# A change to a kernel

A Trainium2 kernel in raw Bass. Each change is traced through the code before it is run; then its result is given, and at the end why.

## The inputs

From the reference program:

~~~python
kernel_name = 'mk_prb_d1_jaxref_r2_24aaca'
_drawn_inputs = setup_inputs
def setup_inputs(seed: int=0):
    np.random.seed(seed)
    _w = jnp.asarray
    def _L0_attn_setup():
        import jax, jax.numpy as jnp
        import numpy as np
        EMB = 512
        HEADS = 16
        HEAD_DIM = EMB // HEADS
        key = jax.random.key(seed)
        ks = jax.random.split(key, 5)
        B, N = (2, 1024)
        x = jax.random.normal(ks[0], (B, N, EMB), dtype=jnp.float32)
        lim_qkv = 1.0 / np.sqrt(EMB)
        qkv_w = jax.random.uniform(ks[1], (3 * EMB, EMB), minval=-lim_qkv, maxval=lim_qkv, dtype=jnp.float32)
        qkv_b = jax.random.uniform(ks[2], (3 * EMB,), minval=-lim_qkv, maxval=lim_qkv, dtype=jnp.float32)
        proj_w = jax.random.uniform(ks[3], (EMB, EMB), minval=-lim_qkv, maxval=lim_qkv, dtype=jnp.float32)
        proj_b = jax.random.uniform(ks[4], (EMB,), minval=-lim_qkv, maxval=lim_qkv, dtype=jnp.float32)
        return {'x': x, 'qkv_w': qkv_w, 'qkv_b': qkv_b, 'proj_w': proj_w, 'proj_b': proj_b}
    _L0_attn_in = _L0_attn_setup()
    def _L0_ffn_setup():
        import jax, jax.numpy as jnp
        import numpy as np
        TOP_K = 2
        key = jax.random.key(seed)
        ks = jax.random.split(key, 6)
        B, S, D, E = (8, 2048, 512, 8)
        s = 1.0 / np.sqrt(D)
        return {'x': jax.random.normal(ks[0], (B, S, D), dtype=jnp.float32), 'Wr': jax.random.normal(ks[1], (D, E), dtype=jnp.float32) * s, 'br': jnp.zeros((E,), dtype=jnp.float32), 'W1': jax.random.normal(ks[2], (E, D, D), dtype=jnp.float32) * s, 'b1': jnp.zeros((E, D), dtype=jnp.float32), 'W2': jax.random.normal(ks[3], (E, D, D), dtype=jnp.float32) * s, 'b2': jnp.zeros((E, D), dtype=jnp.float32)}
    _L0_ffn_in = _L0_ffn_setup()
    _d = {'L0_attn_x': _L0_attn_in['x'], 'L0_attn_qkv_w': _L0_attn_in['qkv_w'], 'L0_attn_qkv_b': _L0_attn_in['qkv_b'], 'L0_attn_proj_w': _L0_attn_in['proj_w'], 'L0_attn_proj_b': _L0_attn_in['proj_b'], 'L0_ffn_Wr': _L0_ffn_in['Wr'], 'L0_ffn_br': _L0_ffn_in['br'], 'L0_ffn_W1': _L0_ffn_in['W1'], 'L0_ffn_b1': _L0_ffn_in['b1'], 'L0_ffn_W2': _L0_ffn_in['W2'], 'L0_ffn_b2': _L0_ffn_in['b2']}
    _x0 = _d['L0_attn_x']
    _d['L0_attn_x'] = jax.random.normal(jax.random.fold_in(jax.random.key(seed), 1), (4, 2048, 512), dtype=_x0.dtype)
    del _x0
    return _d
def setup_inputs(seed=0):
    import zlib
    import numpy as np
    out = dict(_drawn_inputs(seed))
    spreads = {'L0_ffn_br': (0.0, 0.1), 'L0_ffn_b1': (0.0, 0.1), 'L0_ffn_b2': (0.0, 0.1)}
    factors = {'L0_attn_qkv_w': 3.531, 'L0_attn_qkv_b': 4.175, 'L0_attn_proj_b': 3.037}
    for name, (base, spread) in spreads.items():
        noise = np.random.default_rng([zlib.crc32(name.encode()), seed]).standard_normal(out[name].shape)
        drawn = base * np.exp(spread * noise) if base else spread * noise
        out[name] = jnp.asarray(drawn.astype(out[name].dtype))
    for name, factor in factors.items():
        out[name] = (out[name] * factor).astype(out[name].dtype)
    return out
~~~

## The kernel

This version passes the check below. Parts that the changes do not touch are left out, as marked.

~~~python
# ... lines 1 to 5 stand in the diff
U32 = mybir.dt.uint32
ALU = mybir.AluOpType
ACT = mybir.ActivationFunctionType
AX = mybir.AxisListType
P = 128
B, N, C = 4, 2048, 512
H, D = 16, 32
E = 8
EPS = 1e-5
SCALE = float(D) ** -0.5
CC = C // P
TOK = 512
NCH = N // TOK
TT = TOK // P
HQ = H // 4
NQ = B * HQ
# ... lines 22 to 28 stand in the diff
    PER = {k: ORDER.count(k) for k in ("qk", "v", "h", "t")}
    ctx = ExitStack()
    with ctx:
        def sb(name, shape, dt):
# ... lines 33 to 40 stand in the diff
        xt = sb("xt", [P, TT, C], F32)
        xnT_hi = sb("xnT_hi", [P, 2, CC, TOK], F32R)
        xnT_lo = sb("xnT_lo", [P, 2, CC, TOK], F32R)
        h_f = sb("h_f", [P, 2, TOK], F32)
        h_hi = sb("h_hi", [P, 2, TOK], F32R)
        h_lo = sb("h_lo", [P, 2, TOK], F32R)
        qk_hi = sb("qk_hi", [P, 2, TOK], F32R)
        qk_lo = sb("qk_lo", [P, 2, TOK], F32R)
# ... lines 49 to 51 left out
        v_bias = sb("v_bias", [P, C], F32)
        p_bias = sb("p_bias", [P, C], F32)
# ... lines 54 to 60 stand in the diff
        var_sum = sb("var_sum", [P, TT], F32)
        var_eps = sb("var_eps", [P, TT], F32)
# ... lines 63 to 65 left out
        x0T = sb("x0T", [P, CC, B], F32)
        wr_sb = sb("wr_sb", [P, CC, E], F32)
        br_sb = sb("br_sb", [B, E], F32)
        score = sb("score", [B, E], F32)
        top = sb("top", [B, E], F32)
        top_i = sb("top_i", [B, E], U32)
# ... lines 72 to 78 stand in the diff
        flat_ld = [sem(f"flat_ld{i}") for i in range(3)]
        w_hi_done, w_lo_done = sem("w_hi_done"), sem("w_lo_done")
        x_ld = [sem(f"x_ld{i}") for i in range(TT)]
        ln_step, var_summed, var_ready, rstd_done, ln_done = sem("ln_step"), sem("var_summed"), sem("var_ready"), sem("rstd_done"), sem("ln_done")
        ready = {k: sem(f"{k}_ready") for k in ("qk", "v", "h", "t")}
        t_hi, t_lo = sem("t_hi"), sem("t_lo")
        qk_hi_done, qk_lo_done = sem("qk_hi_done"), sem("qk_lo_done")
        v_done, gelu_done, h_hi_done, h_lo_done, h_used = (
            sem(n) for n in ("v_done", "gelu_done", "h_hi_done", "h_lo_done", "h_used"))
        emptied = {"qk": qk_lo_done, "v": v_done, "h": gelu_done, "t": t_lo}
        o_ready, y_added, y_done = sem("o_ready"), sem("y_added"), sem("y_done")
        qk_st = [sem(f"qk_st{i}") for i in range(2)]
        v_st = [sem(f"v_st{i}") for i in range(2)]
        y_st = [sem(f"y_st{i}") for i in range(2)]
        res_ld = [sem(f"res_ld{i}") for i in range(2)]
        b1_ld, bias_half, bias_done = sem("b1_ld"), sem("bias_half"), sem("bias_done")
        NPRE = CC * NW // WP
        NEXP = 2 * 2 * CC * C // WP
# ... lines 97 to 103 stand in the diff
            if last and at >= (NCH - 1) * len(ORDER) and ORDER[at % len(ORDER)] == "t":
                at -= 4
            kind = ORDER[at % len(ORDER)]
            count = (at // len(ORDER)) * PER[kind] + ORDER[: at % len(ORDER) + 1].count(kind)
            if kind == "t":
                return emptied[kind], since(b * NCH * PER[kind], count + TT)
            return emptied[kind], since(b * NCH * PER[kind], count)
        def used_hidden(b, i, j):
            if j == 1:
                return o_ready, b * NCH * TT + i * TT
# ... lines 114 to 121 stand in the diff
                sp.dma_start(x0_sb, x0).then_inc(x0_ld, 16)
                for t in range(TT):
                    sp.dma_start(xt[:, t, :], x[t * P:(t + 1) * P, :]).then_inc(x_ld[t], 16)
                sp.dma_start(wr_sb[:, :, :], wr.rearrange("(c p) e -> p c e", p=P)).then_inc(const_ld, 16)
                sp.dma_start(br_sb[:, :], br.partition_broadcast(B)).then_inc(const_ld, 16)
                sp.dma_start(qk_bias[:, :], qk_bT).then_inc(const_ld, 16)
                for k in range(NPRE):
                    if k == NPRE - 1:
                        sp.wait_ge(w_lo_done, 2)
                    c, part = divmod(k * WP, NW)
                    left = min(WP, NW - part)
                    sp.dma_start(pre_place[k][:, 0:left], wqkvT[c * P:(c + 1) * P, part:part + left]).then_inc(pre_ld[k], 16)
                    if left < WP:
                        sp.dma_start(pre_place[k][:, left:WP], wqkvT[(c + 1) * P:(c + 2) * P, 0:WP - left]).then_inc(pre_ld[k], 16)
# ... lines 136 to 139 left out
                sp.dma_start(top_row[0:1, :].rearrange("p (b e) -> p b e", e=E), top_i[:, :]).then_inc(row_ld, 16)
                for t in range(TT):
                    sp.wait_ge(ready["t"], t + 1)
                    sp.dma_start(xt[:, t, :], x[TOK + t * P:TOK + (t + 1) * P, :]).then_inc(x_ld[t], 16)
                sp.wait_ge(row_ld, 16)
                def picked(b):
                    return [sp.value_load(top_row[0:1, bass.ds(b * E + e, 1)], min_val=0, max_val=E - 1) for e in range(2)]
                def load_piece(b, pick, m):
                    e, mat, c2 = m // 4, m // 2 % 2, m % 2
                    sp.wait_ge(w_lo_done, b * NEXP + NPRE + m - 1)
                    src = (w1, w2)[mat][bass.ds(pick[e], 1), c2 * 2 * P:(c2 + 1) * 2 * P, :]
                    sp.dma_start(stage[:, m % 2, :].rearrange("p (c n) -> p c n", n=C),
# ... lines 152 to 157 stand in the diff
                    for e in range(2):
                        sp.dma_start(b1_sb[:, e, :], b1T[bass.ds(pick[e], 1), :, :].rearrange("a p c -> (a p) c")).then_inc(b1_ld, 16)
                    sp.wait_ge(y_added, b * NCH * TT)
                    for e in range(2):
                        sp.dma_start(x_res[:, e, :], b2[bass.ds(pick[e], 1), :].rearrange("a n -> (a n)").partition_broadcast(P)).then_inc(res_ld[e], 16)
                    for i in range(NCH):
                        tok = b * N + i * TOK
                        for m in range(8):
                            hi_d, lo_d = ((qh_d, ql_d), (kh_d, kl_d))[m // 4]
                            dst = slice(i * TOK, (i + 1) * TOK)
                            sp.wait_ge(qk_lo_done, b * NCH * 8 + i * 8 + m + 1)
                            sp.dma_start(hi_d[bass.ds(b * HQ + m % 4, 1), :, dst].rearrange("a p n -> (a p) n"),
                                         qk_hi[:, m % 2, :].bitcast(F32)).then_inc(qk_st[m % 2], 16)
                            sp.dma_start(lo_d[bass.ds(b * HQ + m % 4, 1), :, dst].rearrange("a p n -> (a p) n"),
                                         qk_lo[:, m % 2, :].bitcast(F32)).then_inc(qk_st[m % 2], 16)
                            if i == 0 and m < NEXP - 2:
                                load_piece(b, pick, m + 2)
                        for t in range(TT):
# ... lines 176 to 181 stand in the diff
                            load_piece(b + 1, next_pick, 1)
                        if not (last and i >= NCH - 2):
                            for t in range(TT):
                                sp.wait_ge(ready["t"], b * NCH * TT + i * TT + TT + t + 1)
                                sp.dma_start(xt[:, t, :], x[bass.ds(tok + 2 * TOK + t * P, P), :]).then_inc(x_ld[t], 16)
                        for t in range(TT):
                            if i == 0 and t < 2:
                                sp.wait_ge(bias_half, b + 1)
                            else:
                                sp.wait_ge(y_added, b * NCH * TT + i * TT + t - 1)
# ... lines 192 to 207 left out
            def _(pool):
                pool.memset(ident[:, :], 0.0).then_inc(zeroed, 1)
                pool.wait_ge(zeroed, 1)
                pool.affine_select(out=ident[:, :], in_=ident[:, :], compare_op=ALU.not_equal, fill=1.0, base=0,
                                   pattern=[[-1, P]], channel_multiplier=1).then_inc(ident_ok, 1)
# ... lines 213 to 216 left out
                pool.memset(minus_half[:, :], -0.5).then_inc(zeroed, 1)
                pool.wait_ge(zeroed, 2)
                inverse_deviation(B, 1, 1)
                inverse_deviation(P, TT, 2)
                def turn(b, last):
                    for i in range(NCH):
                        if not (last and i == NCH - 1):
                            inverse_deviation(P, TT, b * NCH + i + 3)
                        for j in range(8):
                            n = i * 8 + j
                            pool.wait_ge(h_hi_done, b * NCH * 8 + n + 1)
# ... lines 228 to 233 stand in the diff
                                pool.wait_ge(bias_done, b + 1)
                            pool.wait_ge(y_added, b * NCH * TT + n + 1)
# ... lines 236 to 241 left out
            def _(act):
                def transposed_hi(b, n, s, t):
                    act.wait_ge(ready["t"], b * NCH * TT + n + 1)
                    act.activation(xnT_hi[:, s, :, t * P:(t + 1) * P],
                                   rot[bank_of_t(n)][:, :].rearrange("p (c n) -> p c n", n=P), ACT.Copy).then_inc(t_hi, 1)
# ... lines 247 to 254 left out
                def turn(b, last):
                    for i in range(NCH):
                        for m in range(8):
                            n = i * 8 + m
                            act.wait_ge(ready["qk"], b * NCH * 8 + n + 1)
                            if n == 0:
                                act.wait_ge(const_ld, 80)
                            act.wait_ge(qk_st[m % 2], since(b * NCH * 4 * 32, (n // 2) * 32))
                            act.activation(qk_hi[:, m % 2, :], rot[m % 4][:, :], ACT.Identity,
                                           bias=qk_bias[:, m:m + 1]).then_inc(qk_hi_done, 1)
                            if i == 0:
                                before = dmas(1) + dmas(NPRE - 1) if m % 2 else dmas(0)
                                act.wait_ge(stage_ld[m % 2], 16 * before + 16 * (NEXP // 2 * b + m // 2 + 1))
                                act.wait_ge(o_ready, b * NCH * TT)
                                act.activation(we_flat[0][:, m * WP:(m + 1) * WP], stage[:, m % 2, :], ACT.Copy,
                                               scale=0.5 if m // 2 % 2 else 1.0).then_inc(w_hi_done, 1)
                        for j in range(8):
                            n = i * 8 + j
                            if n == 0:
# ... lines 274 to 280 stand in the diff
                turn(0, False)
                with act.Fori(1, B - 1) as b:
# ... lines 283 to 285 left out
            def _(dve):
                dve.wait_ge(x0_ld, 16)
                def combine(rows, cols, stepped, count):
                    r, c = slice(0, rows), slice(0, cols)
# ... lines 290 to 319 left out
                def transposed_lo(b, n, s, t):
                    dve.wait_ge(t_hi, b * NCH * TT + n + 1)
# ... lines 322 to 327 stand in the diff
                for t in range(TT):
                    norm_apply(0, 0, t)
                for k in range(NPRE):
# ... lines 331 to 334 left out
                    dve.tensor_tensor(wq_flat[1][:, k * WP:(k + 1) * WP], pre_place[k],
                                      wq_flat[0][:, k * WP:(k + 1) * WP].bitcast(F32), ALU.subtract).then_inc(w_lo_done, 1)
                    if k == 2:
                        dve.wait_ge(x0_sc, 1)
                        dve.wait_ge(const_ld, 80)
                        dve.tensor_tensor(score[:, :], acc[0][0:B, 0:E], br_sb[:, :], ALU.add).then_inc(x0_step, 1)
# ... lines 341 to 344 left out
                def turn(b, last):
                    for i in range(NCH):
# ... lines 347 to 367 left out
                        for t in range(TT):
                            n = i * TT + t
                            dve.wait_ge(ready["v"], b * NCH * TT + n + 1)
                            dve.wait_ge(v_st[t % 2], since(b * NCH * TT // 2 * 16, (n // 2) * 16))
                            dve.tensor_tensor(v_out[:, t % 2, :], rot[t % 4][:, :], v_bias[:, :], ALU.add).then_inc(v_done, 1)
                        if i == 0:
                            for e in range(2):
                                dve.wait_ge(res_ld[e], b * (NCH * TT // 2 + 1) * 16 + 16)
                            dve.wait_ge(y_done, b * NCH * TT)
                            dve.tensor_tensor(y_bias[:, :], x_res[:, 0, :], x_res[:, 1, :], ALU.add).then_inc(bias_half, 1)
# ... lines 378 to 390 stand in the diff
                            dve.wait_ge(res_ld[t % 2], b * (NCH * TT // 2 + 1) * 16 + (n // 2 + 2) * 16)
                            dve.wait_ge(y_st[t % 2], since(b * NCH * TT // 2 * 16, (n // 2) * 16))
                            dve.tensor_tensor(y_out[:, t % 2, :], acc[t][:, :], x_res[:, t % 2, :], ALU.add).then_inc(y_added, 1)
# ... lines 394 to 398 left out
            def _(pe):
                pe.wait_ge(ident_ok, 1)
# ... lines 401 to 405 left out
                def transpose_tile(b, n, t):
# ... lines 407 to 409 left out
                    op.then_inc(ready["t"], 1)
                def split_product(out, pairs, start, stop):
                    for k, ((lh, ll), (rh, rl)) in enumerate(pairs):
                        pe.matmul(out, lh, rh, start=start and k == 0, stop=False)
                        pe.matmul(out, lh, rl, start=False, stop=False)
                        op = pe.matmul(out, ll, rh, start=False, stop=stop and k == len(pairs) - 1)
                    return op
                for t in range(TT):
                    transpose_tile(0, t, t)
                pe.wait_ge(const_ld, 80)
                for c in range(CC):
# ... lines 421 to 426 stand in the diff
                        pe.wait_ge(t_hi, b * NCH * TT + (i + 1) * TT)
                        pe.wait_ge(t_lo, b * NCH * TT + (i + 1) * TT)
# ... lines 429 to 431 left out
                        for m in range(8):
                            if m > 0:
                                pe.wait_ge(*used_bank(b, i, u, last))
                            cols = slice(m * P, (m + 1) * P)
                            split_product(rot[u % 4][:, :], [((wq_hi[:, c, cols], wq_lo[:, c, cols]), (xnT_hi[:, s, c, :], xnT_lo[:, s, c, :]))
                                                             for c in range(CC)], True, True).then_inc(ready["qk"], 1)
                            u += 1
                        for t in range(TT):
                            pe.wait_ge(*used_bank(b, i, u, last))
                            rows = slice(t * P, (t + 1) * P)
# ... lines 442 to 447 stand in the diff
                                    pe.wait_ge(w_lo_done, b * NEXP + NPRE + (j // 4 + 1) * 4)
                                pe.wait_ge(*used_bank(b, i, u, last))
                                e, cols = j // 4, slice(j % 4 * P, (j % 4 + 1) * P)
                                split_product(rot[u % 4][:, :], [((we_hi[:, e, 0, c, cols], we_lo[:, e, 0, c, cols]), (xnT_hi[:, s, c, :], xnT_lo[:, s, c, :]))
                                                                 for c in range(CC)], True, True).then_inc(ready["h"], 1)
# ... lines 453 to 458 left out
                            if j > 0:
                                k = j - 1
                                pe.wait_ge(h_hi_done, b * NCH * 8 + i * 8 + k + 1)
                                pe.wait_ge(h_lo_done, b * NCH * 8 + i * 8 + k + 1)
                                for t in range(TT):
                                    if k == 0:
                                        pe.wait_ge(y_added, since(b * NCH * TT, i * TT + t + 1 - TT))
                                    rows = slice(t * P, (t + 1) * P)
                                    op = split_product(acc[t][:, :], [((h_hi[:, k % 2, rows], h_lo[:, k % 2, rows]),
                                                                       (we_hi[:, k // 4, 1, k % 4, :], we_lo[:, k // 4, 1, k % 4, :]))],
                                                       k == 0, k == 7)
                                    if k == 7:
                                        op.then_inc(o_ready, 1)
                                if k < 7:
                                    op.then_inc(h_used, 1)
                turn(0, False)
# ... lines 475 to 481 stand in the diff
    NP = KT // 2
    QR = 4 * TOK // P
    SLOTS = 7
    AHEAD = 6
# ... lines 486 to 495 left out
    ctx = ExitStack()
    with ctx:
        def sb(name, shape, dt):
# ... lines 499 to 513 stand in the diff
        o_inv = sb("o_inv", [P, TOK], F32)
        sum_t = sb("sum_t", [P, QR], F32)
        inv_t = sb("inv_t", [P, QR], F32)
        st_ps = [ctx.enter_context(nc.psum_tensor(f"st_ps{i}", [P, TOK], F32)) for i in range(SB)]
# ... lines 518 to 532 stand in the diff
        TURNS = NQ // 2
        SK = 4 * KT
        STEPS = ["USUSUSUVSSUSUUSUS", "USUSUSUVSSUSUUSUS", "USUSUSUVZSSUSUUSUS", "USUSUSUVZSSUSUUSUS",
                 "USUSUSUVSSUSUUSUS", "USUSUSUVSSUSUUSUS", "USUSUSUVTSSUSUUSUS", "USUSUSUVZSSUSUUSUS"]
        FIRST = sum(s.count("U") for s in STEPS[AHEAD:])
        PARTS_AT = [at for _, _, _, at in PARTS]
        FILLS = [(j, i, step) for j in range(NP) for i, step in enumerate(STEPS[j]) if step in "UTZ"]
        PLACE = {(j, i): p for p, (j, i, _) in enumerate(FILLS)}
        PLACES = -(-len(FILLS) // RING) * RING
        TURNED = [p for p, (_, _, step) in enumerate(FILLS) if step == "T"][0]
        UNIT_PLACE = [p for p, (j, _, step) in enumerate(FILLS) if step == "U" and j >= AHEAD]
# ... lines 544 to 583 left out
        with nc.Block() as block:
            @block.sync
            def _(sp):
# ... lines 587 to 592 left out
                def load_query_part(it, qc, part):
                    src = (qh_d, ql_d, qh_d)[part]
                    sp.dma_start(q_x[qc][part * D:(part + 1) * D, :, :].bitcast(F32),
                                 src[it, :, qc * TOK:(qc + 1) * TOK].rearrange("(h d) n -> d h n", d=D)).then_inc(q_ld[qc], 16)
                def load_queries(it, qc):
                    for part in range(3):
                        load_query_part(it, qc, part)
# ... lines 600 to 603 left out
                def spread_sums(read):
                    sp.wait_ge(bank_read, read)
                    sp.dma_start(sum_t[:, :], sum_raw[0:P:D, :]).then_inc(sum_ld, 16)
                def store_inverse(count):
                    sp.wait_ge(inv_done, count)
                    sp.dma_start(inv_d.rearrange("h (r n) -> (h r) n", n=QR), inv_t[:, :]).then_inc(inv_st, 16)
                def spread_inverse(count):
# ... lines 611 to 613 left out
                    for h in range(4):
                        sp.dma_start(o_inv[h * D:(h + 1) * D, :], inv_d[h, :].partition_broadcast(D)).then_inc(inv_ld, 16)
                def store_group(turn0, it, qc, count):
                    dst = o_d[it, :, qc * TOK:(qc + 1) * TOK]
# ... lines 618 to 628 stand in the diff
                load_shift(1, 0)
                def turn(L, first, last):
                    for g in range(G):
                        u, qc = g // QC, g % QC
                        it, more = L * 2 + u, not (last and u == 1)
                        def load(part, score):
                            if part < 4 and more:
                                sp.wait_ge(st_ready, L * G * SK + g * SK + score)
                                if qc < 3:
                                    load_keys(it + 1, 1 - u, (4 * qc + part) // 3, (4 * qc + part) % 3)
# ... lines 639 to 661 left out
                        if not (first and g == 0):
                            store_group(L, it - 1 if qc == 0 else it, (qc - 1) % QC, L * G + g)
# ... lines 664 to 668 left out
                store_inverse(NQ * QC)
                spread_inverse(NQ * QC)
                store_group(0, NQ - 1, QC - 1, NQ * QC)
# ... lines 672 to 687 stand in the diff
                    pool.tensor_tensor(o_inv[:, :], o_raw[:, :], o_inv[:, :], ALU.mult).then_inc(o_done, 1)
                def pair(at, i, slot):
# ... lines 690 to 766 left out
            def _(dve):
                def unit(base, n):
                    dve.wait_ge(unit_ready, base + n + 1)
                    dve.reduce_max(unit_max[:, n // 4, n % 4:n % 4 + 1], mx_ps[UNIT_PLACE[n] % RING][:, :], AX.X).then_inc(bank_read, 1)
                def rows(count, read):
                    dve.wait_ge(bank_read, read)
                    dve.wait_ge(rows_ready, count - 1)
                    dve.reduce_max(row_max[:, :], unit_max[:, :, :], AX.X).then_inc(max_done, 1)
                def gather(groups, at, place, read):
                    dve.wait_ge(sum_done, groups * NS + PARTS_BY[at])
                    if at == PARTS_AT[0]:
                        if not (isinstance(groups, int) and groups == 0):
                            dve.wait_ge(sum_ld, groups * 16)
                        dve.tensor_copy(sum_raw[:, :], mx_ps[place % RING][:, :]).then_inc(bank_read, 1)
                    else:
                        dve.wait_ge(bank_read, read)
                        dve.tensor_tensor(sum_raw[:, :], mx_ps[place % RING][:, :], sum_raw[:, :], ALU.add).then_inc(bank_read, 1)
                def invert(count):
                    dve.wait_ge(sum_ld, count * 16)
# ... lines 786 to 794 stand in the diff
                    unit(UN, n)
                def turn(L, first, last):
                    for g in range(G):
                        for j in range(NP):
                            ahead = 2 if j >= AHEAD else 1
                            units = 0
                            for i, step in enumerate(STEPS[j]):
                                if step == "U":
                                    n, units = unit_at(j, i), units + 1
                                    if not (last and g + ahead >= G):
                                        if n == 0:
                                            dve.wait_ge(max_done, L * G + g + 2)
# ... lines 807 to 823 left out
            def _(pe):
                def emptied(L, g, place, first, last):
                    if place - RING == TURNED:
                        pe.wait_ge(shift_done, L * G + g + 2)
                    elif not (first and reads(g, place - RING, first, last) == 0):
                        pe.wait_ge(bank_read, read_count(L, g, place - RING, first, last))
                def unit(n, u, qc):
                    h, t, kc = n // (4 * TT), n // 4 % TT, n % 4
                    pe.matmul(mx_ps[UNIT_PLACE[n] % RING][:, :], q_x[qc][0:R, h, t * P:(t + 1) * P], k_x[u][0:R, h, kc * 512:(kc + 1) * 512],
                              start=True, stop=True).then_inc(unit_ready, 1)
# ... lines 834 to 836 left out
                def values(L, n, u, kt):
                    pe.wait_ge(exp_done, L * G * SK + 4 * n + 4)
                    for h in range(4):
                        rows = slice(h * D, (h + 1) * D)
                        op = pe.matmul(o_ps[rows, :], v_sb[u][:, kt, rows], p_sb[:, (L * G * KT + n) % SLOTS, h, :], start=(kt == 0), stop=(kt == KT - 1))
                    op.then_inc(pv_done, 1)
                def sums(L, g, i, place):
# ... lines 844 to 848 left out
                        pe.wait_ge(pair_done, (L * G + g) * NA + adds)
                    for h in range(4):
# ... lines 851 to 864 stand in the diff
                        if step == "U":
                            emptied(0, -1, PLACE[j, i], True, False)
                            unit(unit_at(j, i), 0, 1)
                        elif step == "T":
                            emptied(0, -1, TURNED, True, False)
                            turn_rows(1)
                def turn(L, first, last):
                    for g in range(G):
                        u, qc = g // QC, g % QC
                        def next_unit(j, i):
                            n = unit_at(j, i)
                            ahead = 2 if j >= AHEAD else 1
                            nu, nq = (g + ahead) % G // QC, (g + ahead) % QC
                            if last and g + ahead >= G:
                                return
                            if n == 0:
                                pe.wait_ge(q_ld[nq], (L * 2 + (g + ahead) // QC + 1) * 48)
                                if (g + ahead) // QC > 0 or not first:
                                    pe.wait_ge(k_ld[nu], (L + (g + ahead) // G + nu) * 192)
                            emptied(L, g, PLACE[j, i], first, last)
# ... lines 885 to 890 stand in the diff
                            pe.matmul(st_ps[bank(g, m)][:, :], k_x[u][:, h, kt * P:(kt + 1) * P], q_x[qc][:, h, :],
                                      start=True, stop=True).then_inc(st_ready, 1)
                        def products(j):
                            if j == 0:
                                if not (first and g == 0):
                                    for kt in (KT - 2, KT - 1):
                                        values(L, (g - 1) * KT + kt, (g - 1) % G // QC, kt)
# ... lines 898 to 937 left out
def output_stage(nc, proj_wT, o_d, y_d, out):
    NC2 = B * NCH
    ctx = ExitStack()
    with ctx:
        def sb(name, shape, dt):
            return ctx.enter_context(nc.sbuf_tensor(name, shape, dt))
        def sem(name):
            return ctx.enter_context(nc.semaphore(name))
# ... lines 946 to 959 left out
        with nc.Block() as block:
# ... lines 961 to 1030 left out
            def _(pe):
                pe.wait_ge(w_lo_done, CC)
                def turn(b):
                    for i in range(NCH):
                        pe.wait_ge(lo_done, b * NCH * CC + (i + 1) * CC)
                        for t in range(TT):
                            n = i * TT + t
                            pe.wait_ge(sum_done, since(b * NCH * TT, n - 7))
                            rows = slice(t * P, (t + 1) * P)
# ... lines 1040 to 1047 left out
def block_kernel(nc, x, qkv_wT, qk_bT, v_b, proj_wT, proj_b, wr, br, w1, b1T, w2, b2, out):
    def scratch(name, shape):
        return nc.dram_tensor(name, shape, F32, kind="Internal").ap()
    qh_d, ql_d, kh_d, kl_d, o_d = (scratch(n, (NQ, P, N)) for n in ("q_hi_d", "q_lo_d", "k_hi_d", "k_lo_d", "o_d"))
    v_d = scratch("v_d", (NQ, P, KT, P))
    y_d = scratch("y_d", (B * N, C))
# ... lines 1054 to 1062 stand in the diff
    import concourse.bacc as bacc
    from concourse.bass_utils import run_bass_kernel_spmd
    a = {k: np.asarray(v) for k, v in inputs.items()}
    arrays = {
        "x": a["L0_attn_x"],
        "qkv_wT": a["L0_attn_qkv_w"].T,
        "qk_bT": a["L0_attn_qkv_b"][0:2 * C].reshape(2 * CC, P).T,
        "v_b": a["L0_attn_qkv_b"][2 * C:],
        "proj_wT": a["L0_attn_proj_w"].T,
        "proj_b": a["L0_attn_proj_b"],
# ... lines 1073 to 1086 left out
~~~

## The check

Each version is built for the chip and then run in the instruction-level simulator with its race detector on. The run must end, and the outputs must be finite and agree with the reference within bounds. A version can fail by a data race, a semaphore race, a deadlock, NaN or inf, wrong values, a read of memory that it has not written, or a refusal by the build. The simulator fills memory that was never written with NaN and refuses most reads of bytes that still belong to an earlier tile.

## Change 1, to the kernel above

~~~diff
--- before.py
+++ after.py
@@ -1,5 +1,6 @@
 import concourse.bass as bass
 from concourse import mybir
+from collections import namedtuple
 from contextlib import ExitStack
 F32 = mybir.dt.float32
 F32R = mybir.dt.float32r
@@ -22,7 +23,13 @@
 KT = N // P
 def since(base, count):
     return max(base + count, 0) if isinstance(base, int) else base + count
-def dense_stage(nc, x, x0, wqkvT, qk_bT, v_b, wr, br, w1, b1T, w2, b2, proj_b, qh_d, ql_d, kh_d, kl_d, v_d, y_d):
+Front = namedtuple("Front", "space ident ident_ok unit_max row_max head_ld q_ld unit_ready bank_read max_done ones_ok")
+def front_keys(front):
+    return front.space[0:3 * D + 1, 0:4 * N].rearrange("p (h n) -> p h n", n=N)
+def front_queries(front, qc):
+    at = 4 * N + qc * 4 * TOK
+    return front.space[0:3 * D + 1, at:at + 4 * TOK].rearrange("p (h n) -> p h n", n=TOK)
+def dense_stage(nc, front, x, x0, wqkvT, qk_bT, v_b, wr, br, w1, b1T, w2, b2, proj_b, qh_d, ql_d, kh_d, kl_d, v_d, y_d):
     NW = 3 * C
     WP = 2 * C
     ORDER = ["qk"] * 8 + ["v"] * 4 + ["h", "h", "t"] * 4
@@ -33,8 +40,8 @@
             return ctx.enter_context(nc.sbuf_tensor(name, shape, dt))
         def sem(name):
             return ctx.enter_context(nc.semaphore(name))
-        wq_hi = sb("wq_hi", [P, CC, NW], F32R)
-        wq_lo = sb("wq_lo", [P, CC, NW], F32R)
+        wq_flat = [front.space[:, i * CC * NW:(i + 1) * CC * NW] for i in range(2)]
+        wq_hi, wq_lo = (w.rearrange("p (c n) -> p c n", n=NW) for w in wq_flat)
         we_hi = sb("we_hi", [P, 2, 2, CC, C], F32R)
         we_lo = sb("we_lo", [P, 2, 2, CC, C], F32R)
         stage = sb("stage", [P, 2, WP], F32)
@@ -54,7 +61,7 @@
         y_bias = sb("y_bias", [P, C], F32)
         qk_bias = sb("qk_bias", [P, 8], F32)
         b1_sb = sb("b1_sb", [P, 2, CC], F32)
-        ident = sb("ident", [P, P], F32)
+        ident, ident_ok = front.ident, front.ident_ok
         stats = sb("stats", [P, TT, 6], F32)
         mean = sb("mean", [P, TT], F32)
         mean_gap = sb("mean_gap", [P, TT], F32)
@@ -72,7 +79,7 @@
         top_row = sb("top_row", [1, B * E], U32)
         rot = [ctx.enter_context(nc.psum_tensor(f"rot{i}", [P, 512], F32)) for i in range(4)]
         acc = [ctx.enter_context(nc.psum_tensor(f"acc{i}", [P, 512], F32)) for i in range(TT)]
-        const_ld, x0_ld, row_ld, zeroed, ident_ok = (sem(n) for n in ("const_ld", "x0_ld", "row_ld", "zeroed", "ident_ok"))
+        const_ld, x0_ld, row_ld, zeroed = (sem(n) for n in ("const_ld", "x0_ld", "row_ld", "zeroed"))
         x0_norm, x0_tr, x0_sbd, x0_sc, x0_step, x0_top = (
             sem(n) for n in ("x0_norm", "x0_tr", "x0_sbd", "x0_sc", "x0_step", "x0_top"))
         stage_ld = [sem(f"stage_ld{i}") for i in range(2)]
@@ -97,7 +104,6 @@
         flat = [t[:, :, :].rearrange("p s n -> p (s n)") for t in (h_f, v_out, x_res)]
         pre_place = [stage[:, 0, :], stage[:, 1, :]] + flat + [stage[:, 1, :]]
         pre_ld = [stage_ld[0], stage_ld[1]] + flat_ld + [stage_ld[1]]
-        wq_flat = [w[:, :, :].rearrange("p c n -> p (c n)") for w in (wq_hi, wq_lo)]
         we_flat = [w[:, :, :, :, :].rearrange("p e m c n -> p (e m c n)") for w in (we_hi, we_lo)]
         def used_bank(b, i, u, last):
             at = i * len(ORDER) + u - 4
@@ -114,8 +120,13 @@
             return h_used, since(b * NCH * 7, i * 7 + max(j - 1, 0))
         def bank_of_t(n):
             return n if n < TT else (8 + 4 + 3 * (n % TT) + 2) % 4
-        def bank_of_h(j):
-            return (8 + 4 + 3 * (j // 2) + j % 2) % 4
+        def bank_of_h(j, end):
+            return j % 2 if end else (8 + 4 + 3 * (j // 2) + j % 2) % 4
+        UN = 4 * TT * (N // 512)
+        UNITS = [(0, 0), (0, 0)] + [(4, 6)] * 6 + [(0, 4)]
+        assert sum(sum(u) for u in UNITS) == UN
+        def first_unit(j):
+            return sum(sum(u) for u in UNITS[:j])
         with nc.Block() as block:
             @block.sync
             def _(sp):
@@ -152,6 +163,18 @@
                                  src.rearrange("a (c p) n -> (a p) c n", p=P)).then_inc(stage_ld[m % 2], 16)
                 for m in range(2):
                     load_piece(0, picked(0), m)
+                def load_front():
+                    sp.wait_ge(ready["v"], B * NCH * TT)
+                    for i in range(2):
+                        sp.wait_ge(qk_st[i], B * NCH * 4 * 32)
+                    for qc in range(2):
+                        for part, src in enumerate((qh_d, ql_d, qh_d)):
+                            sp.dma_start(front_queries(front, qc)[part * D:(part + 1) * D, :, :].bitcast(F32),
+                                         src[0, :, qc * TOK:(qc + 1) * TOK].rearrange("(h d) n -> d h n", d=D)).then_inc(front.q_ld[qc], 16)
+                        for h in range(2 * qc, 2 * qc + 2):
+                            for part, src in enumerate((kh_d, kh_d, kl_d)):
+                                sp.dma_start(front_keys(front)[part * D:(part + 1) * D, h, :].bitcast(F32),
+                                             src[0, h * D:(h + 1) * D, :]).then_inc(front.head_ld[h], 16)
                 def turn(b, last):
                     pick = picked(b)
                     sp.wait_ge(gelu_done, b * NCH * PER["h"])
@@ -176,6 +199,8 @@
                             sp.wait_ge(v_done, b * NCH * TT + i * TT + t + 1)
                             sp.dma_start(v_d[bass.ds(b * HQ, HQ), :, i * TT + t, :].rearrange("q p d -> p q d"),
                                          v_out[:, t % 2, :].rearrange("p (q d) -> p q d", d=P)).then_inc(v_st[t % 2], 16)
+                        if i == NCH - 1 and last:
+                            load_front()
                         if i == NCH - 1 and not last:
                             next_pick = picked(b + 1)
                             load_piece(b + 1, next_pick, 0)
@@ -228,6 +253,11 @@
                             pool.wait_ge(*used_hidden(b, i, j))
                             pool.tensor_tensor(h_lo[:, n % 2, :], h_f[:, n % 2, :], h_hi[:, n % 2, :].bitcast(F32),
                                                ALU.subtract).then_inc(h_lo_done, 1)
+                            if last and i == NCH - 1 and 2 <= j < 6:
+                                pool.wait_ge(ready["v"], B * NCH * TT)
+                                pool.wait_ge(h_lo_done, b * NCH * 8 + n + 1)
+                                pool.memset(front_keys(front)[3 * D:3 * D + 1, j - 2, :].bitcast(F32), 1.0).then_inc(front.ones_ok, 1)
+                                pool.wait_ge(front.ones_ok, j - 1)
                         for t in range(TT):
                             n = i * TT + t
                             if n == 0:
@@ -274,7 +304,7 @@
                                 act.wait_ge(b1_ld, b * 32 + 32)
                             act.wait_ge(ready["h"], b * NCH * 8 + n + 1)
                             act.wait_ge(h_lo_done, since(b * NCH * 8, n - 1))
-                            act.activation(h_f[:, j % 2, :], rot[bank_of_h(j)][:, :], ACT.Gelu,
+                            act.activation(h_f[:, j % 2, :], rot[bank_of_h(j, last and i == NCH - 1)][:, :], ACT.Gelu,
                                            bias=b1_sb[:, j // 4, j % 4:j % 4 + 1]).then_inc(gelu_done, 1)
                             if j % 2 and not (last and i == NCH - 1):
                                 transposed_hi(b, i * TT + TT + j // 2, (i + 1) % 2, j // 2)
@@ -322,6 +352,10 @@
                     dst = slice(t * P, (t + 1) * P)
                     dve.tensor_tensor(xnT_lo[:, s, :, dst], rot[bank_of_t(n)][:, :].rearrange("p (c n) -> p c n", n=P),
                                       xnT_hi[:, s, :, dst].bitcast(F32), ALU.subtract).then_inc(t_lo, 1)
+                def units(start, count):
+                    for n in range(start, start + count):
+                        dve.wait_ge(front.unit_ready, n + 1)
+                        dve.reduce_max(front.unit_max[:, n // 4, n % 4:n % 4 + 1], rot[2 + n % 2][:, :], AX.X).then_inc(front.bank_read, 1)
                 for t in range(TT):
                     norm_stats(0, 0, t)
                 norm_combine(0, 0)
@@ -378,13 +412,22 @@
                             dve.wait_ge(bias_half, b + 1)
                             dve.scalar_tensor_tensor(out=y_bias[:, :], in0=y_bias[:, :], scalar=0.5, in1=p_bias[:, :],
                                                      op0=ALU.mult, op1=ALU.add).then_inc(bias_done, 1)
+                        end = last and i == NCH - 1
                         for j in range(8):
                             n = i * 8 + j
+                            if end:
+                                units(first_unit(j), UNITS[j][0])
                             dve.wait_ge(gelu_done, b * NCH * 8 + n + 1)
                             dve.wait_ge(*used_hidden(b, i, j))
                             dve.tensor_copy(h_hi[:, j % 2, :], h_f[:, j % 2, :]).then_inc(h_hi_done, 1)
+                            if end:
+                                units(first_unit(j) + UNITS[j][0], UNITS[j][1])
                             if j % 2 and not (last and i == NCH - 1):
                                 transposed_lo(b, i * TT + TT + j // 2, (i + 1) % 2, j // 2)
+                        if end:
+                            units(first_unit(8), UNITS[8][1])
+                            dve.wait_ge(front.bank_read, UN)
+                            dve.reduce_max(front.row_max[:, :], front.unit_max[:, :, :], AX.X).then_inc(front.max_done, 1)
                         for t in range(TT):
                             n = i * TT + t
                             dve.wait_ge(o_ready, b * NCH * TT + n + 1)
@@ -421,6 +464,51 @@
                     last_op = pe.matmul(acc[0][0:B, 0:E], x0T[:, c, :], wr_sb[:, c, :], start=(c == 0), stop=(c == CC - 1))
                 last_op.then_inc(x0_sc, 1)
                 pe.wait_ge(x0_step, 1)
+                def unit(n):
+                    h, t, kc = n // (4 * TT), n // 4 % TT, n % 4
+                    if n == 0:
+                        pe.wait_ge(front.q_ld[0], 48)
+                    if n % (4 * TT) == 0:
+                        pe.wait_ge(front.head_ld[h], 48)
+                    if n < 2:
+                        pe.wait_ge(v_done, B * NCH * TT - 1 + n)
+                    else:
+                        pe.wait_ge(front.bank_read, n - 1)
+                    pe.matmul(rot[2 + n % 2][:, :], front_queries(front, 0)[0:3 * D, h, t * P:(t + 1) * P],
+                              front_keys(front)[0:3 * D, h, kc * 512:(kc + 1) * 512], start=True, stop=True).then_inc(front.unit_ready, 1)
+                def last_hidden(s):
+                    for j in range(9):
+                        n = first_unit(j)
+                        if j < 8:
+                            if j < 2:
+                                pe.wait_ge(v_done, B * NCH * TT - 3 + j)
+                            else:
+                                pe.wait_ge(gelu_done, B * NCH * 8 - 8 + j - 1)
+                            e, cols = j // 4, slice(j % 4 * P, (j % 4 + 1) * P)
+                            for c in range(CC):
+                                op = split_product(rot[bank_of_h(j, True)][:, :], [((we_hi[:, e, 0, c, cols], we_lo[:, e, 0, c, cols]),
+                                                                                    (xnT_hi[:, s, c, :], xnT_lo[:, s, c, :]))], c == 0, c == CC - 1)
+                                if UNITS[j][0]:
+                                    unit(n + c)
+                            op.then_inc(ready["h"], 1)
+                        n += UNITS[j][0]
+                        if j > 0:
+                            k = j - 1
+                            pe.wait_ge(h_hi_done, B * NCH * 8 - 8 + k + 1)
+                            pe.wait_ge(h_lo_done, B * NCH * 8 - 8 + k + 1)
+                            for t in range(TT):
+                                if k == 0:
+                                    pe.wait_ge(y_added, B * NCH * TT - 2 * TT + t + 1)
+                                rows = slice(t * P, (t + 1) * P)
+                                op = split_product(acc[t][:, :], [((h_hi[:, k % 2, rows], h_lo[:, k % 2, rows]),
+                                                                   (we_hi[:, k // 4, 1, k % 4, :], we_lo[:, k // 4, 1, k % 4, :]))],
+                                                   k == 0, k == 7)
+                                if k == 7:
+                                    op.then_inc(o_ready, 1)
+                                elif t == TT - 1:
+                                    op.then_inc(h_used, 1)
+                                for m in range(UNITS[j][1] * t // TT, UNITS[j][1] * (t + 1) // TT):
+                                    unit(n + m)
                 def turn(b, last):
                     for i in range(NCH):
                         s = i % 2
@@ -442,6 +530,9 @@
                             split_product(rot[u % 4][:, :], [((xnT_hi[:, s, c, rows], xnT_lo[:, s, c, rows]), (wq_hi[:, c, 2 * C:], wq_lo[:, c, 2 * C:]))
                                                              for c in range(CC)], True, True).then_inc(ready["v"], 1)
                             u += 1
+                        if last and i == NCH - 1:
+                            last_hidden(s)
+                            continue
                         for j in range(9):
                             if j < 8:
                                 if i == 0:
@@ -475,7 +566,7 @@
                 with pe.Fori(1, B - 1) as b:
                     turn(b, False)
                 turn(B - 1, True)
-def attention_stage(nc, qh_d, ql_d, kh_d, kl_d, v_d, inv_d, o_d):
+def attention_stage(nc, front, qh_d, ql_d, kh_d, kl_d, v_d, inv_d, o_d):
     R = 3 * D
     QC = N // TOK
     UN = 4 * TT * (N // 512)
@@ -499,15 +590,13 @@
             return ctx.enter_context(nc.sbuf_tensor(name, shape, dt))
         def sem(name):
             return ctx.enter_context(nc.semaphore(name))
-        k_x = [sb(f"k_x{i}", [R + 1, 4, N], F32R) for i in range(2)]
-        q_x = [sb(f"q_x{i}", [R + 1, 4, TOK], F32R) for i in range(QC)]
+        k_x = [front_keys(front), sb("k_x1", [R + 1, 4, N], F32R)]
+        q_x = [front_queries(front, i) for i in range(2)] + [sb(f"q_x{i}", [R + 1, 4, TOK], F32R) for i in range(2, QC)]
         v_sb = [sb(f"v_sb{i}", [P, KT, P], F32) for i in range(2)]
         p_sb = sb("p_sb", [P, SLOTS, 4, TOK], F32)
         p_pair = sb("p_pair", [P, 4, 4, TOK], F32)
         ones = sb("ones", [P, D], F32)
-        ident = sb("ident_b", [P, P], F32)
-        unit_max = sb("unit_max", [P, 4 * TT, N // 512], F32)
-        row_max = sb("row_max", [P, 4 * TT], F32)
+        ident, unit_max, row_max = front.ident, front.unit_max, front.row_max
         shift = sb("shift", [4 * TT, P], F32R)
         o_raw = sb("o_raw", [P, TOK], F32)
         sum_raw = sb("sum_raw", [P, TOK], F32)
@@ -518,15 +607,14 @@
         mx_ps = [ctx.enter_context(nc.psum_tensor(f"mx_ps{i}", [P, 512], F32)) for i in range(RING)]
         o_ps = ctx.enter_context(nc.psum_tensor("o_ps", [P, TOK], F32))
         k_ld = [sem(f"k_ld{i}") for i in range(2)]
-        head_ld = [sem(f"head_ld{i}") for i in range(4)]
-        q_ld = [sem(f"q_ld{i}") for i in range(QC)]
+        q_ld = front.q_ld
         v_ld = [sem(f"v_ld{i}") for i in range(2)]
         shift_ld, o_st = sem("shift_ld"), sem("o_st")
-        zeroed, ident_ok, ones_ok = sem("zeroed_b"), sem("ident_ok_b"), sem("ones_ok")
-        st_ready, unit_ready, rows_ready = sem("st_ready"), sem("unit_ready"), sem("rows_ready")
+        ones_ok, unit_ready, bank_read, max_done = front.ones_ok, front.unit_ready, front.bank_read, front.max_done
+        st_ready, rows_ready = sem("st_ready"), sem("rows_ready")
         pv_done, sum_done = sem("pv_done"), sem("sum_done")
         exp_done, o_copied, shift_done = sem("exp_done"), sem("o_copied"), sem("shift_done")
-        bank_read, max_done, inv_done, o_done = sem("bank_read"), sem("max_done"), sem("inv_done"), sem("o_done")
+        inv_done, o_done = sem("inv_done"), sem("o_done")
         pair_done, joined = sem("pair_done"), sem("joined")
         sum_ld, inv_st, inv_ld = sem("sum_ld"), sem("inv_st"), sem("inv_ld")
         G = 2 * QC
@@ -618,11 +706,7 @@
                     sp.lower_val(dst.offset * 4)
                     sp.wait_ge(o_done, count)
                     sp.dma_start(dst, o_inv[:, :]).then_inc(o_st, 16)
-                load_queries(0, 0)
-                for h in range(4):
-                    for part, src in enumerate((kh_d, kh_d, kl_d)):
-                        sp.dma_start(k_x[0][part * D:(part + 1) * D, h, :].bitcast(F32), src[0, h * D:(h + 1) * D, :]).then_inc(head_ld[h], 16)
-                for qc in range(1, QC):
+                for qc in range(2, QC):
                     load_queries(0, qc)
                 for quarter in range(4):
                     load_values(0, 0, quarter)
@@ -672,16 +756,10 @@
                 sp.wait_ge(o_st, NQ * QC * 16)
             @block.gpsimd
             def _(pool):
-                pool.memset(ident[:, :], 0.0).then_inc(zeroed, 1)
-                pool.wait_ge(zeroed, 1)
-                pool.affine_select(out=ident[:, :], in_=ident[:, :], compare_op=ALU.not_equal, fill=1.0, base=0,
-                                   pattern=[[-1, P]], channel_multiplier=1).then_inc(ident_ok, 1)
-                pool.wait_ge(ident_ok, 1)
                 pool.memset(ones[:, :], 1.0).then_inc(ones_ok, 1)
-                for i in range(2):
-                    pool.wait_ge(ones_ok, i + 1)
-                    pool.memset(k_x[i][R:R + 1, :, :].bitcast(F32), 1.0).then_inc(ones_ok, 1)
-                pool.wait_ge(ones_ok, 3)
+                pool.wait_ge(ones_ok, 5)
+                pool.memset(k_x[1][R:R + 1, :, :].bitcast(F32), 1.0).then_inc(ones_ok, 1)
+                pool.wait_ge(ones_ok, 6)
                 def normalise(count):
                     pool.wait_ge(inv_ld, count * 64)
                     pool.wait_ge(o_copied, count)
@@ -786,9 +864,6 @@
                     if not (isinstance(count, int) and count == 1):
                         dve.wait_ge(inv_st, (count - 1) * 16)
                     dve.reciprocal(inv_t[:, :], sum_t[:, :]).then_inc(inv_done, 1)
-                for n in range(UN):
-                    unit(0, n)
-                rows(1, UN)
                 for n in range(FIRST):
                     if n == 0:
                         dve.wait_ge(max_done, 1)
@@ -851,14 +926,7 @@
                         op = pe.matmul(mx_ps[place % RING][h * D:(h + 1) * D, :], ones[:, :], p_pair[:, slot, h, :],
                                        start=True, stop=True)
                     op.then_inc(sum_done, 1)
-                pe.wait_ge(q_ld[0], 48)
-                for n in range(UN):
-                    if n % (4 * TT) == 0:
-                        pe.wait_ge(head_ld[n // (4 * TT)], 48)
-                    emptied(0, -2 if n < FIRST else -1, UNIT_PLACE[n], True, False)
-                    unit(n, 0, 0)
-                pe.wait_ge(ident_ok, 1)
-                pe.wait_ge(ones_ok, 3)
+                pe.wait_ge(ones_ok, 5)
                 pe.wait_ge(q_ld[1], 48)
                 for j in range(AHEAD, NP):
                     for i, step in enumerate(STEPS[j]):
@@ -885,6 +953,8 @@
                             unit(n, nu, nq)
                         def scores(m):
                             kt, h = m // 4, m % 4
+                            if m == 0 and first and g == QC:
+                                pe.wait_ge(ones_ok, 6)
                             if m == 0:
                                 pe.wait_ge(shift_ld, (L * G + g + 1) * 16)
                             pe.wait_ge(exp_done, since(L * G * SK, score_read(g, m)))
@@ -1054,9 +1124,22 @@
     x0 = x[:, 0, :]
     xf = x.rearrange("b n c -> (b n) c")
     of = out.rearrange("b n c -> (b n) c")
-    dense_stage(nc, xf, x0, qkv_wT, qk_bT, v_b, wr, br, w1, b1T, w2, b2, proj_b, qh_d, ql_d, kh_d, kl_d, v_d, y_d)
-    inv_d = scratch("inv_d", (4, TOK))
-    attention_stage(nc, qh_d, ql_d, kh_d, kl_d, v_d, inv_d, o_d)
+    ctx = ExitStack()
+    with ctx:
+        front = Front(space=ctx.enter_context(nc.sbuf_tensor("front", [P, 4 * N + 2 * 4 * TOK], F32R)),
+                      ident=ctx.enter_context(nc.sbuf_tensor("ident", [P, P], F32)),
+                      ident_ok=ctx.enter_context(nc.semaphore("ident_ok")),
+                      unit_max=ctx.enter_context(nc.sbuf_tensor("unit_max", [P, 4 * TT, N // 512], F32)),
+                      row_max=ctx.enter_context(nc.sbuf_tensor("row_max", [P, 4 * TT], F32)),
+                      head_ld=[ctx.enter_context(nc.semaphore(f"head_ld{i}")) for i in range(4)],
+                      q_ld=[ctx.enter_context(nc.semaphore(f"q_ld{i}")) for i in range(N // TOK)],
+                      unit_ready=ctx.enter_context(nc.semaphore("unit_ready")),
+                      bank_read=ctx.enter_context(nc.semaphore("bank_read")),
+                      max_done=ctx.enter_context(nc.semaphore("max_done")),
+                      ones_ok=ctx.enter_context(nc.semaphore("ones_ok")))
+        dense_stage(nc, front, xf, x0, qkv_wT, qk_bT, v_b, wr, br, w1, b1T, w2, b2, proj_b, qh_d, ql_d, kh_d, kl_d, v_d, y_d)
+        inv_d = scratch("inv_d", (4, TOK))
+        attention_stage(nc, front, qh_d, ql_d, kh_d, kl_d, v_d, inv_d, o_d)
     output_stage(nc, proj_wT, o_d, y_d, of)
 def kernel(**inputs):
     import numpy as np
~~~

### Trace

1. Hunks in diff order.
 - `namedtuple` import, `Front`, `front_keys` and `front_queries`: views of one SBUF buffer `space`.
 - `dense_stage`: `wq_hi`/`wq_lo` become views of `front.space`; `ident`, `ident_ok` come from `front`.
 - `bank_of_h(j, end)`, `UNITS`, `first_unit`.
 - SP `load_front`: loads `front_queries` 0 and 1 and four key heads; `q_ld`, `head_ld`.
 - Pool: four memsets of key row 96, `ones_ok`.
 - ACT: Gelu bank choice in the last chunk.
 - DVE: `units`, `row_max`, `bank_read`, `max_done`.
 - PE: `unit`, `last_hidden`, with `continue` over the old loop.
 - `attention_stage`: buffers and semaphores from `front`; the first loads, ident set-up, first 64 units and first `rows` are removed; `ones_ok` thresholds move to 5 and 6.
 - `block_kernel`: allocates `front` around both stages.

2. Layout. `space` has 4·2048 + 2·4·512 = 12288 columns. `wq_flat` takes two spans of CC·NW = 4·1536 = 6144, so 0–6143 and 6144–12287, exactly filling it. Keys take 0–8191, query 0 takes 8192–10239, query 1 takes 10240–12287. Keys and queries are disjoint; both overlay the weights. Dense SBUF grows by `unit_max` (256 bytes) and `row_max` (64 bytes); attention exchanges equal sizes. The total cannot be formed from the printed lines.

3. Can a front load overwrite weights still being read? The last readers are the V products, `wq_hi[:, c, 2 * C:]`, incrementing `ready["v"]`. Four turns × 4 chunks × 4 tiles give 64, and `sp.wait_ge(ready["v"], B * NCH * TT)` asks for 64. The qk products come earlier on PE, and the Trainium skill's TensorE page says matmuls complete in program order. Hidden products read only `we`. The ACT/DVE writers of the weights precede PE through `w_lo_done`. Pool asks for the same 64 before its memset. The overlay is ordered.

4. Are the DRAM sources landed? Each parity of `qk_st` receives 4 m × 2 DMAs × 16 = 128 per chunk, times 16 chunks = 2048. `load_front` waits for B·NCH·4·32 = 2048 on both, the full total, so no partial DMA count can satisfy it. Query loads add 3·16 = 48 to `q_ld[qc]`; each head adds 48 to `head_ld[h]`. Waits of 48 mean all three parts.

5. Bank handover in the last chunk. V tile t sits in `rot[t]`.
 - Hidden j=0 uses bank 0 and waits `v_done` 64−3 = 61, the t=0 tile. j=1 waits 62 for bank 1.
 - Unit 0 uses bank 2 after 63; unit 1 uses bank 3 after 64.
 - j=2 waits `gelu_done` 120+1 = 121, Gelu 0 out of bank 0; j=7 waits 126, Gelu 5 out of bank 1.
 - Unit 2 waits `bank_read` 1, unit 63 waits 62: the unit two earlier, same bank.
 ACT reads `rot[j % 2]` under the same `last and i == NCH - 1`, so it reads the bank PE wrote. Hidden accumulation interleaves with units, but in different banks; a unit's `start=True` clears only its own bank's bits, per the Trainium skill's PSUM page. No two engines share a bank here without waits that order them.

6. Unit numbering. `UNITS` sums 6·10 + 4 = 64 = UN, and `first_unit` gives 0, 0, 0, 10, …, 50, 60 for j = 0, 1, 2, 3, …, 7, 8. On PE at j=2, units 0–3 follow the four c steps; then six spread over t as 1, 2, 1, 2 make 4–9. j=8 emits 60–63, one per t. DVE reads 0–3 before copy j=2, 4–9 after it, and 60–63 after the loop. Each unit gets one read.

7. Can PE and DVE wait on each other? Unit 2 needs `bank_read` 1, so DVE must have finished copies 0 and 1. Copy 1 needs Gelu 1, issued by hidden 1, already done, and the previous chunk's `o_ready`. PE's k=0 product precedes hidden 2 and needs only copy 0 and Pool's h_lo. Then PE signals `ready["h"]` for j=2 after unit 3, which needs only `bank_read` 2. Before units 4–9 PE needs copy 1. Unit 6 needs `bank_read` 5: unit 4 is read after copy 2, which needs Gelu 2 (already signalled) and `h_used` 3·7+1, from k=0. The pattern repeats at j=5: copy 5 needs k=3, issued in iteration j=4. At j=8, k=7 needs copy 7, which precedes DVE's reads 54–59 and 60–63; copy 7 needs k=5, issued at j=6. No cycle appears.

8. Does SP feed PE in time? `load_front` is placed after the last chunk's V stores, which wait for `v_done` 64. V tiles precede `last_hidden`, so SP reaches it without a unit. PE's `q_ld[0]` wait is therefore reachable. `y_added` in `last_hidden` asks 64−8+t+1 = 57+t; the replaced line gives 48+12+t+1−4 = 57+t. `h_used` still rises once per k<7.

9. Pool's additions. For j=2..5, the memset covers row 96 of head 0..3, raising `ones_ok` to 1..4, each waited on. DMAs write rows 0–95, so bytes are disjoint; units read `[0:3 * D]`, never row 96. Start partition 96 was also the removed memset's start. The row's first readers are scores in attention, after PE's `ones_ok` ≥ 5. Pool alone increments this semaphore in order.

10. DVE finish: `bank_read` ≥ 64, then `row_max` from [P,16,4] to [P,16], `max_done` = 1. Attention's removed code left `unit_ready` 64, `bank_read` 64, `max_done` 1; the new state is identical, so `unit(UN, n)` and `read_count` keep their offsets. The definitions of `reads` and `read_count` are left out, but those inputs are unchanged.

11. What left with the removed attention block? `ident_ok`: PE already waits for it at the start of dense, and `ident` is the same buffer. Queries 0 and 1 are loaded earlier; the loop now starts at 2, and `q_ld[1]` ≥ 48 is still waited on. Keys for head h: PE waited on every `head_ld` in dense. The wait for `k_x[1]` ones moved to `m == 0 and first and g == QC`; g=4 is the first group with u=1, and earlier units of u=1 read `[0:R]`. `ones_ok` 6 is the k_x[1] memset, and pe's 5 covers `ones`. Is query row 96 read unwritten? The unchanged `load_shift` writes it and `shift_ld` is waited on before scores.

12. Lifetimes: `front` is held by the outer ExitStack, so neither memory nor semaphores are recycled between the stages. `rot` and `mx_ps` may share PSUM, but DVE's last `bank_read` wait and the existing stage boundary stand between them.

13. Weighing: nothing certain was found. The riskiest new access is the front DMA and memset into weight space during the last chunk, closed by `ready["v"]` ≥ 64; next is the PE/DVE unit interleave, closed by matching `first_unit` order. Residual doubt is the 320 extra SBUF bytes and left-out lines. The forecast is a pass.

Verdict before the run: it passes the check (chance of passing: 88 in 100).

### Result

The version passed the check. It also gave the right result on a Trainium2 chip.

## Why change 1 passed

A near version failed with a data race:

~~~text
RaceCondition: Serialization hazard (Pool instruction with Q7 core 6 writing SBUF partitions 96-111 then Pool instruction with Q7 core 0 writing SBUF partitions 96-111): the earlier instruction is Pool instruction #208 and engine Pool is only synchronized with Pool instructions through #206 when the current instruction issues; two Q7 cores both reading, or both writing, the same 16 SBUF partitions at the same time can corrupt data and hang the Pool engine (seen on trn2 hardware). Make the Pool engine wait for the earlier instruction's completion before it issues the current one.
Earlier instruction:
[cut]
~~~

From that version to this one:

~~~diff
--- before.py
+++ after.py
@@ -256,5 +256,7 @@
                             if last and i == NCH - 1 and 2 <= j < 6:
                                 pool.wait_ge(ready["v"], B * NCH * TT)
+                                pool.wait_ge(h_lo_done, b * NCH * 8 + n + 1)
                                 pool.memset(front_keys(front)[3 * D:3 * D + 1, j - 2, :].bitcast(F32), 1.0).then_inc(front.ones_ok, 1)
+                                pool.wait_ge(front.ones_ok, j - 1)
                         for t in range(TT):
                             n = i * TT + t
~~~

The place most easily broken is Pool's added memset, `pool.memset(front_keys(front)[3 * D:3 * D + 1, j - 2, :].bitcast(F32), 1.0)`. It starts at partition 96, so Q7 core 0 writes that row. The neighbouring `pool.tensor_tensor(h_lo[:, n % 2, :], ...)` starts at partition 0, so its core 6 covers 96–111.

The near version lacked both waits. Its message reports core 6 writing 96–111, then core 0 writing 96–111, with Pool synchronized only through #206 while the earlier instruction is #208. That pair is the `h_lo` subtraction followed by the memset: of the printed Pool instructions only the row-96 memsets start at partition 96, and the one in attention already waits for `ones_ok` 5.

The rule comes from the message: Pool must wait for the earlier instruction before another core makes the same kind of access, a read or a write, to the same 16 partitions. The message speaks of partitions, and here the bytes are disjoint. The Trainium skill's GPSIMD page agrees that consecutive Pool instructions are no barrier between cores.

`pool.wait_ge(h_lo_done, b * NCH * 8 + n + 1)` closes the pair; at j = 2 it asks for 96 + 26 + 1 = 123. `pool.wait_ge(front.ones_ok, j - 1)` closes the reverse pair, memset then next subtraction; removing that line alone is not run. In attention the waits for `ones_ok` 5 and 6 surround the other row-96 memset, as 2 and 3 did before the change.

The trace in hindsight. The forecast was right. Steps 3 to 8 carry it, but the hazard of the near version was never examined: step 9 notes the `ones_ok` waits, checks bytes and order, and omits the `h_lo_done` wait and the Q7 cores.

Step 7 is false in "PE signals `ready["h"]` for j=2 after unit 3": `op` is the c = 3 hidden product, issued before unit 3, so it needs `bank_read` 1. Also false there: "`h_used` 3·7+1"; the last turn adds 84, giving 106. Its "needs only copy 0 and Pool's h_lo" leaves out `y_added`, for which PE also waits at k = 0; the 57 to 60 asked for there come from the previous chunk, earlier in DVE's order. The absence of a cycle survives all three.

The `w_lo_done` ordering in step 3 and `load_shift` in step 11 rested on left-out lines. The pass settles step 13's doubt about SBUF space.

To carry over. When a Pool instruction that starts at a nonzero partition is placed between full-height Pool instructions, map each operand's partitions to Q7 cores from its own start, and check for a completion wait before and after it, even where the bytes are disjoint.
